# A change to a kernel

A Trainium2 kernel in Tile. Each change is traced through the code before it is run; then its result is given, and at the end why.

## The reference

~~~python
import numpy as np
import jax
import jax.numpy as jnp
def _softmax(x, axis=-1):
    return jax.nn.softmax(x, axis=axis)
def _gelu(x):
    return jax.nn.gelu(x, approximate=True)
def _silu(x):
    return jax.nn.silu(x)
def _sigmoid(x):
    return jax.nn.sigmoid(x)
def _layernorm(x, axis=-1, eps=1e-05):
    m = jnp.mean(x, axis=axis, keepdims=True)
    v = jnp.var(x, axis=axis, keepdims=True)
    return (x - m) / jnp.sqrt(v + eps)
def _scatter_add(tgt, idx, src, axis=0):
    return tgt.at[idx].add(src)
def _segment_sum(src, seg, n):
    return jax.ops.segment_sum(src, seg, n)
kernel_name = 'mk_gnn_preln_d1_gnn_r16_14283c'
def setup_inputs(seed: int=0):
    np.random.seed(seed)
    _w = jnp.asarray
    def _rec_inputs():
        import jax
        import jax.numpy as jnp
        _gk = jax.random.key(seed)
        x = -0.000202 + 1 * jax.random.normal(jax.random.fold_in(_gk, 1), (6250, 128), jnp.float32)
        src = jax.random.randint(jax.random.fold_in(_gk, 2), (200000,), 0, 6250, jnp.int32)
        dst = jnp.minimum((6250 * jax.random.uniform(jax.random.fold_in(_gk, 3), (200000,)) ** 2.0).astype(jnp.int32), 99999)
        _o = jnp.argsort(dst, stable=True)
        src = src[_o]
        dst = dst[_o]
        return (x, src, dst)
    x, src, dst = _rec_inputs()
    def _L0_gnn_setup():
        import jax, jax.numpy as jnp
        import numpy as np
        N = 3125
        E = 50000
        DIN = 128
        H = 256
        DOUT = 128
        NEG_SLOPE = 0.01
        def _lin(key, din, dout):
            return jax.random.normal(key, (din, dout), jnp.float32) * (1.0 / np.sqrt(din))
        def _sage_conv(x, src, dst, Wl, bl, Wr):
            agg = jax.ops.segment_max(x[src], dst, num_segments=x.shape[0])
            agg = jnp.where(jnp.isfinite(agg), agg, 0.0)
            return agg @ Wl + bl + x @ Wr
        key = jax.random.key(seed)
        ks = jax.random.split(key, 10)
        return {'x': jax.random.normal(ks[0], (N, DIN), jnp.float32), 'edge_index': jax.random.randint(ks[1], (2, E), 0, N, dtype=jnp.int64), 'Wl1': _lin(ks[2], DIN, H), 'bl1': jnp.zeros((H,), jnp.float32), 'Wr1': _lin(ks[3], DIN, H), 'Wl2': _lin(ks[4], H, H), 'bl2': jnp.zeros((H,), jnp.float32), 'Wr2': _lin(ks[5], H, H), 'Wl3': _lin(ks[6], H, DOUT), 'bl3': jnp.zeros((DOUT,), jnp.float32), 'Wr3': _lin(ks[7], H, DOUT)}
    _L0_gnn_all = _L0_gnn_setup()
    _L0_gnn_in = {k: v for k, v in _L0_gnn_all.items() if k in ('Wl1', 'bl1', 'Wr1', 'Wl2', 'bl2', 'Wr2', 'Wl3', 'bl3', 'Wr3')}
    del _L0_gnn_all
    return {'x': x, 'src': src, 'dst': dst, 'L0_gnn_Wl1': _L0_gnn_in['Wl1'], 'L0_gnn_bl1': _L0_gnn_in['bl1'], 'L0_gnn_Wr1': _L0_gnn_in['Wr1'], 'L0_gnn_Wl2': _L0_gnn_in['Wl2'], 'L0_gnn_bl2': _L0_gnn_in['bl2'], 'L0_gnn_Wr2': _L0_gnn_in['Wr2'], 'L0_gnn_Wl3': _L0_gnn_in['Wl3'], 'L0_gnn_bl3': _L0_gnn_in['bl3'], 'L0_gnn_Wr3': _L0_gnn_in['Wr3']}
def reference(x, src, dst, L0_gnn_Wl1, L0_gnn_bl1, L0_gnn_Wr1, L0_gnn_Wl2, L0_gnn_bl2, L0_gnn_Wr2, L0_gnn_Wl3, L0_gnn_bl3, L0_gnn_Wr3):
    import jax
    import jax.numpy as jnp
    def _L0_gnn_ref(x, edge_index, Wl1, bl1, Wr1, Wl2, bl2, Wr2, Wl3, bl3, Wr3):
        import jax, jax.numpy as jnp
        import numpy as np
        N = 3125
        E = 50000
        DIN = 128
        H = 256
        DOUT = 128
        NEG_SLOPE = 0.01
        def _lin(key, din, dout):
            return jax.random.normal(key, (din, dout), jnp.float32) * (1.0 / np.sqrt(din))
        def _sage_conv(x, src, dst, Wl, bl, Wr):
            agg = jax.ops.segment_max(x[src], dst, num_segments=x.shape[0])
            agg = jnp.where(jnp.isfinite(agg), agg, 0.0)
            return agg @ Wl + bl + x @ Wr
        src, dst = (edge_index[0], edge_index[1])
        h = jax.nn.leaky_relu(_sage_conv(x, src, dst, Wl1, bl1, Wr1), NEG_SLOPE)
        h = jax.nn.leaky_relu(_sage_conv(h, src, dst, Wl2, bl2, Wr2), NEG_SLOPE)
        h = jax.nn.leaky_relu(_sage_conv(h, src, dst, Wl3, bl3, Wr3), NEG_SLOPE)
        return h
    edge_index = jnp.stack([src, dst])
    h = jnp.maximum(_layernorm(x, axis=-1), 0.0)
    x = x + _L0_gnn_ref(h, edge_index, L0_gnn_Wl1, L0_gnn_bl1, L0_gnn_Wr1, L0_gnn_Wl2, L0_gnn_bl2, L0_gnn_Wr2, L0_gnn_Wl3, L0_gnn_bl3, L0_gnn_Wr3)
    return x
_drawn_inputs = setup_inputs
def setup_inputs(seed=0):
    import zlib
    import numpy as np
    out = dict(_drawn_inputs(seed))
    spreads = {'L0_gnn_bl1': (0.0, 0.27), 'L0_gnn_bl2': (0.0, 0.1), 'L0_gnn_bl3': (0.0, 0.285)}
    factors = {}
    for name, (base, spread) in spreads.items():
        noise = np.random.default_rng([zlib.crc32(name.encode()), seed]).standard_normal(out[name].shape)
        drawn = base * np.exp(spread * noise) if base else spread * noise
        out[name] = jnp.asarray(drawn.astype(out[name].dtype))
    for name, factor in factors.items():
        out[name] = (out[name] * factor).astype(out[name].dtype)
    return out
~~~

## The kernel

This version passes the check below. Parts that the changes do not touch are left out, as marked.

~~~python
import itertools
from contextlib import ExitStack
import concourse.bass as bass
import concourse.tile as tile
from concourse import mybir
from concourse._compat import with_exitstack
from concourse.masks import make_identity
F32 = mybir.dt.float32
F32R = mybir.dt.float32r
BF16 = mybir.dt.bfloat16
I32 = mybir.dt.int32
I16 = mybir.dt.int16
U8 = mybir.dt.uint8
I8 = mybir.dt.int8
AF = mybir.ActivationFunctionType
# ... lines 16 to 21 stand in the diff
R = 127
T = 1573
CUT = 64
CB = 32
# ... lines 26 to 47 stand in the diff
    nc = tc.nc
    N, D = x.shape
    (E,) = src.shape
    H = Wl1.shape[1]
    assert D == P and H == 2 * P and Wl3.shape[1] == D
    NT = -(-N // R)
    NG = NT // 2
    TAIL = N - (NT - 1) * R
    assert NT == 50 and 2 * P <= 256
    FULL = E // T
    REST = E - FULL * T
    assert FULL == P - 1 and 0 < REST and E + P <= P * T
# ... lines 60 to 81 stand in the diff
        return {"n": NARROW, "m": MIDDLE, "w": WIDE + [None] * NV}[w][i]
    TILES = [[tile_of(u) for u in units] for units in GROUPS]
    LISTS = (GROUPS[0], GROUPS[2], GROUPS[1], GROUPS[3], GROUPS[4])
    NL = len(LISTS)
    LISTED = {u: (k, i) for k, units in enumerate(LISTS) for i, u in enumerate(units)}
    assert all(len(CAPS[k]) == len(LISTS[k]) and CAPS[k][0] < DEEP[k] for k in range(NL))
    dram = ctx.enter_context(tc.tile_pool(name="dram", bufs=1, space=bass.MemoryType.DRAM))
    const = ctx.enter_context(tc.tile_pool(name="const", bufs=1))
    psum = ctx.enter_context(tc.tile_pool(name="psum", bufs=1, space=bass.MemoryType.PSUM))
    main = ExitStack()
    keep = main.enter_context(tc.tile_pool(name="keep", bufs=1))
    node = main.enter_context(tc.tile_pool(name="node", bufs=1))
    ring = main.enter_context(tc.tile_pool(name="ring", bufs=1))
    fields = ExitStack()
    edge = fields.enter_context(tc.tile_pool(name="edge", bufs=1, side="right"))
# ... lines 97 to 122 left out
    first = setup.enter_context(tc.tile_pool(name="first", bufs=1))
    samples = first.tile([NS, 4], I32, name="samples")
    nc.sync.dma_start(samples, dst.rearrange("(p k w) -> p k w", k=4, w=WIN)[:, :, 0])
    srci = first.tile([P, T], I32, tag="ends", name="srci")
# ... lines 127 to 133 left out
    iota_f = const.tile([P, P], F32, name="iota_f")
    nc.gpsimd.iota(iota_f, pattern=[[1, P]], base=0, channel_multiplier=0,
                   allow_small_or_imprecise_dtypes=True)
# ... lines 137 to 170 left out
    before = const.tile([P, P], F32, name="before")
    nc.vector.tensor_scalar(before, iota_f, part_f, None, op0=OP.is_gt)
# ... lines 173 to 205 left out
    tot_s = first.tile([P, NT], F32, name="tot_s")
    nc.vector.tensor_copy(tot_s, below_p[:, 0, :])
    win_f = first.tile([P, NT], F32, name="win_f")
    nc.vector.tensor_tensor_scan(win_f, ones[:, :NT], tot_s, -1.0, op0=OP.mult, op1=OP.add)
# ... lines 210 to 212 left out
    win_i = first.tile([P, NT], I32, name="win_i")
    nc.vector.tensor_copy(win_i, win_f)
    nc.vector.tensor_scalar(node_f, node_f, -0.5, None, op0=OP.add)
    c_i = first.tile([P, T], I32, tag="c_i", name="c_i")
# ... lines 217 to 229 stand in the diff
    nc.vector.tensor_scalar(slope, used, SLOPE, None, op0=OP.mult)
    cap = const.tile([P, 1], F32, name="cap")
    nc.vector.tensor_scalar(cap, used, 2.0, -1.0, op0=OP.mult, op1=OP.add)
    nc.vector.tensor_scalar(cap, cap, BIG, None, op0=OP.mult)
    low = const.tile([P, 1], F32, name="low")
    nc.vector.tensor_scalar(low, used, -1.0, BIG, op0=OP.add, op1=OP.mult)
# ... lines 236 to 239 left out
    def ln_stats(b):
        st = first.tile([P, XB, 6], F32, tag="st", name="st", bufs=2)
# ... lines 242 to 266 left out
    def ln_pairs(b):
        h, pr, hT = hs[b % 2], prs[b], hTb[b % 2]
# ... lines 269 to 328 left out
    def sorted_check():
        shift = first.tile([P, P], F32, name="shift")
        nc.vector.tensor_scalar(shift, iota_f, part_f, 1.0, op0=OP.subtract, op1=OP.is_equal)
        ends_n = first.tile([P, 2], F32, name="ends_n")
        nc.vector.tensor_scalar(ends_n[:, 0:1], dsti[:, T - 1 :], 1.0, None, op0=OP.add)
        nc.vector.tensor_scalar(ends_n[:, 1:2], dsti[:, 0:1], 1.0, None, op0=OP.add)
        last_p = psum.tile([P, 1], F32, tag="tr", name="last_p")
        nc.tensor.matmul(last_p, shift, ends_n[:, 0:1], start=True, stop=True)
        falls = first.tile([P, T], F32, tag="c_i", name="falls")
        nc.vector.tensor_tensor(falls[:, 1:], dsti[:, 1:], dsti[:, : T - 1], op=OP.is_lt)
        nc.vector.reduce_sum(bad[:, 1:2], falls[:, 1:], axis=AX.X)
        nc.vector.tensor_tensor(bad[:, 0:1], ends_n[:, 1:2], last_p, op=OP.is_lt)
# ... lines 341 to 347 left out
        nc.vector.tensor_scalar(upto, iota_f, part_f, None, op0=OP.is_ge)
# ... lines 349 to 377 left out
    picked = [edge.tile([P, len(LISTS[k]), DEEP[k]], I16, name=f"picked{k}") for k in range(NL)]
# ... lines 379 to 382 left out
    def list_consts():
        for k in range(NL):
            m = DEEP[k]
            nc.vector.tensor_scalar(down[k], iota_f[:, : m + 1], -1.0, float(m), op0=OP.mult, op1=OP.add)
            reach = min(CAPS[k][0] + 4 * PACK[k], m - 1)
            most = [0 if v > reach else P * sum(c >= v for c in CAPS[k]) or FEW for v in range(m, 0, -1)]
            for n, g in itertools.groupby(range(m), key=lambda i: most[i]):
                g = list(g)
                nc.vector.memset(lim[k][:, g[0] : g[-1] + 1], float(n))
# ... lines 392 to 395 left out
        assert [u for u in us] == [(w, i + j) for j in range(len(us))]
# ... lines 397 to 407 left out
    def slots_of(us):
        w, i = us[0]
        if w == "n":
            return CB
        if w == "m":
            return CUT_B
        return CUT if w == "w" and i < NW else CUT_V
# ... lines 415 to 422 left out
    def mask_rows(us, S):
# ... lines 424 to 426 left out
        nc.vector.tensor_tensor(
            past, iota_f[:, None, :W].to_broadcast([P, n, W]), count_of(us)[:, :, None].to_broadcast([P, n, W]),
            op=OP.is_ge,
        )
        nc.vector.scalar_tensor_tensor(r[:, :, :W], past, float(PAST), r[:, :, :W], op0=OP.mult, op1=OP.max)
    def flag_rows(us, S):
        n, W = len(us), width_of(us)
        r = rows_of(us)
        wide, virtual = us[0][0] != "n", us[0][0] == "w" and us[0][1] >= NW
        J = slots_of(us)
        b = S(3, I32, n, J)
# ... lines 438 to 446 stand in the diff
            repeated(seen, b, J)
            if not virtual:
# ... lines 449 to 455 stand in the diff
        one_less = slice(0, J - 1)
        if virtual:
            left, seen = S(0, I32, n, J), S(1, I32, n, J)
            for t in (o, b):
                nc.vector.memset(t[:, :, J - 1 :], 0)
            nc.vector.tensor_tensor(left, o, b, op=OP.bitwise_or)
            repeated(seen, o, J)
            repeated(seen, b, J)
            nc.vector.tensor_tensor(b, b, o, op=OP.bitwise_or)
            nc.vector.tensor_tensor(o, left, b, op=OP.bitwise_xor)
            x = rows_of([("x", i - NW) for _, i in us])
# ... lines 467 to 472 left out
        if W > J:
            nc.vector.tensor_scalar(f[:, :, J:], r[:, :, J:W], float(PAST), float(LEAF), op0=OP.is_lt, op1=OP.mult)
            nc.vector.tensor_tensor(r[:, :, J:W], r[:, :, J:W], f[:, :, J:], op=OP.add)
    def pick_rows(k, i0, us, S):
        n, W, m = len(us), width_of(us), DEEP[k]
        whole = S(0, F32, n, W)
        nc.vector.tensor_copy(whole, rows_of(us)[:, :, :W])
        top = S(2, F32, n, m)
        for i in range(n):
            for o in range(0, m, 8):
                nc.vector.max(out=top[:, i, o : o + 8], in_=whole[:, i, :])
                if o + 8 < m:
# ... lines 485 to 491 stand in the diff
    def rank_rows(k, S, pool):
        n, V = len(LISTS[k]), DEEP[k] + 1
        eq, run = S(0, F32, V, n), S(2, F32, V, n)
# ... lines 495 to 497 left out
        nc.vector.tensor_tensor_scan(
            run.rearrange("p v n -> p (v n)"), ones[:, 0:1].to_broadcast([P, V * n]), eq.rearrange("p v n -> p (v n)"),
            0.0, op0=OP.mult, op1=OP.add,
        )
        sums = pool.tile([P, 3, max(DEEP) + 1], F32, tag="sums", name="sums")
# ... lines 503 to 511 left out
        at = pool.tile([P, len(LISTS[0])], F32, tag="rank_f", name="rank_f")
# ... lines 513 to 536 left out
    gap_t = const.tile([P, PAUSE], F32, name="gap_t")
# ... lines 538 to 546 left out
    def load_ell(k):
        n = len(LISTS[k])
        rows = picks[k].rearrange("(p q) m -> p q m", q=n)
        nc.sync.dma_start(ell[k], rows)
        for c in range(4):
            at = min(CAPS[k][0] + c * PACK[k], DEEP[k] - PACK[k])
            nc.sync.dma_start(deep[k][c * FEW : (c + 1) * FEW, :], rows[:FEW, 0, at : at + PACK[k]])
    last_i = keep.tile([P, VT], I32, name="last_i")
    mask_v = keep.tile([P, NV * P], BF16, name="mask_v")
    def virtual():
# ... lines 557 to 577 left out
        nc.tensor.matmul(v_p, before, nrow, start=True, stop=False)
# ... lines 579 to 604 left out
        has = first.tile([P, VT], F32, name="has_v")
        nc.vector.tensor_scalar(has, nrow, 1.0, None, op0=OP.min)
        starts = first.tile([P, VT, NV * P], BF16, tag="pr0", name="starts", bufs=2)
        for c in range(VT):
# ... lines 609 to 611 left out
        st_p = psum.tile([P, 2, 512], F32, tag="pg", name="st_p", bufs=3)
        for h in range(2):
            to = min(512, NV * P - h * 512)
            for c in range(VT):
# ... lines 616 to 621 stand in the diff
        nc.vector.tensor_tensor(pos_i, of_p[:, :, 0], by_row, op=OP.add)
        nc.vector.tensor_tensor(rem, of_p[:, :, 1], by_row, op=OP.subtract)
        nc.vector.tensor_tensor(rem, rem, of_p[:, :, 2], op=OP.min)
        nc.vector.tensor_scalar(
            mask_v, st_p.rearrange("p h c -> p (h c)")[:, : NV * P], -2.0, 1.0, op0=OP.mult, op1=OP.add
        )
        nc.vector.tensor_scalar(mask_v, mask_v, BIG, None, op0=OP.mult)
        last = first.tile([P, VT], F32, name="last")
        nc.vector.scalar_tensor_tensor(last, ve, -float(NV * P + 1), has, op0=OP.add, op1=OP.mult)
        nc.vector.tensor_scalar(last, last, 0.0, float(NV * P), op0=OP.min, op1=OP.add)
        nc.vector.tensor_copy(last_i, last)
        beyond = first.tile([P, VT], F32, name="beyond")
        nc.vector.tensor_scalar(beyond, ve, float(NV * P), None, op0=OP.is_gt)
        nc.vector.reduce_sum(over[:, NL : NL + 1], beyond, axis=AX.X)
    def window_check():
        for i, (c0, c1, n) in enumerate(
            ((26, NT, WINDOW[0]), (11, 26, WINDOW[1]), (VT, 11, 2 * CUT))
        ):
# ... lines 640 to 653 stand in the diff
            nc.vector.tensor_tensor(t[:, :, :, :w], t[:, :, :, :w], t[:, :, :, w : 2 * w], op=OP.min)
        nc.vector.tensor_reduce(
# ... lines 656 to 665 stand in the diff
        i = 0
        while i < n:
            k = next(k for k, units in enumerate(PLANES) if us[i] in units)
            m = 1
# ... lines 670 to 676 stand in the diff
                nc.tensor.transpose(p[:, c, :], v[:, i + c, :], ident_b)
            part = v8[:, i * P : (i + m) * P]
            nc.scalar.copy(part.rearrange("g (c k) -> g c k", k=P), p[:, :m, :])
            nc.sync.dma_start(idx[k][:, at * P : (at + m) * P], part)
            stored[k] += m * P
            i += m
    BATCH = 5
    assert NG % BATCH == 0
    def load_w(w, name, pool):
        k = w.shape[0] // P
# ... lines 687 to 705 stand in the diff
        nc.vector.tensor_sub(b3[:, 2, :FO], rest[:, :FO], b3[:, 1, :FO])
        t = const.tile([3, FO], BF16, name=f"bias3_{i}")
        for k in range(3):
            nc.sync.dma_start(t[k : k + 1, :], b3[:, k, :FO])
        bias3.append(t)
    sizes = (2400, 1200, 1200, 1200)
    scratch = [
        first.tile([P, n], F32, tag=tag, name=f"scratch{i}", bufs=1 + (i == 0))
        for i, (n, tag) in enumerate(zip(sizes, ("pr0", "hs0", "hs1", "hTb0")))
    ]
    def view(flat, dt, a, b):
        n = a * b // (2 if dt == I16 else 1)
        v = flat[:, :n]
        return (v if dt == F32 else v.bitcast(dt)).rearrange("p (a b) -> p a b", b=b)
    def S_first(i, dt, a, b):
        return view(scratch[i], dt, a, b)
    own = first.tile([P, 1], F32, name="own")
    nc.vector.scalar_tensor_tensor(own, part_f, 1.0, used, op0=OP.add, op1=OP.mult)
    own_b = keep.tile([P, 4], U8, name="own_b")
    nc.vector.tensor_copy(own_b, own.to_broadcast([P, 4]))
# ... lines 726 to 732 stand in the diff
    places(0, 26)
    for i in range(24, NN):
        row(("n", i))
    for i in range(NM):
# ... lines 737 to 755 stand in the diff
        n = len(LISTS[k]) * P
        nc.sync.dma_start(s[n : n + 1, :], floor[:, :f])
        nc.sync.dma_start(s[n + 1 :, :], zeros[:, :f])
    for f, s in joined.items():
        nc.sync.dma_start(s[NV * P :, :], zeros[:, :f])
    def halves(layer, a, h):
        F = widths[layer]
        K = F // P
# ... lines 764 to 766 left out
        hT = hTs[a % len(hTs)]
        nc.scalar.copy(hT[:, :K, :R], hT_p[:, :, :R])
        nc.sync.dma_start(across[layer][a, :, :], hT[:, :K, :].rearrange("p k f -> p (k f)"))
# ... lines 770 to 778 stand in the diff
    for h in h_ts:
        nc.vector.memset(h, -BIG)
    hTs = [node.tile([P, 2, P], F32, name=f"hT{i}") for i in range(3)]
    for hT in hTs:
        nc.vector.memset(hT[:, :, R:], 0.0)
# ... lines 784 to 786 left out
    def load_idx(b, layer, k, gs):
        n, w = len(gs), IW[k]
        assert stored[k] == w and n * w <= max(IW)
        t = work.tile([P, max(IW)], U8, tag="idx", name="idx_sb", bufs=IDX)
        g0 = min(gs)
# ... lines 792 to 800 left out
    def load_pair(layer, n, g):
        F = widths[layer]
        pr = work.tile([P, 2, 2, F], F32R, tag="pair", name="pair_sb", bufs=3)
        nc.sync.dma_start(pr.bitcast(F32), pair_of(layer, g))
        pair_q[layer, n, g] = pr
    def parts_of(k):
        units = PLANES[k]
        for i0 in range(0, len(units), HOT // P):
# ... lines 809 to 820 left out
        at = of + (c + (odd if s else 0)) * P
# ... lines 822 to 829 left out
    def products(step, s, p):
        layer, k, g, (_, w, c, odd_u), n = step
        alone = odd_u is not None
        pr = pair_q[layer, n, g]
        K = widths[layer] // P
        c0, pw, _ = next(q for q in parts_of(k) if q[0] <= c < q[0] + q[1] // P)
# ... lines 836 to 849 left out
    def maxima(step, s, p, acc):
        layer, k, g, (c, w, _, odd_u), _ = step
        units = PLANES[k]
# ... lines 853 to 867 left out
    class Listed:
# ... lines 869 to 879 left out
        def release(self, t):
            q, j = self.seq[t]
            if j % self.n:
                return
            assert here_now[0] >= listed_at[self.k]
            n = min(self.n, self.long(q) - j)
            self.lets[q, j // self.n] = let = ring.tile([P, 4], I32, tag="let", name="let", bufs=14)
            of = ell[self.k][:, q, j : j + n] if q >= 0 else deep[self.k][:, j : j + n]
            nc.scalar.activation(let[:, :n], of, AF.Identity, scale=1.0)
        def gather(self, t):
            q, j = self.seq[t]
            b, i = divmod(j, self.B)
            if i == 0:
                self.tiles[q, b] = ring.tile([P, self.B, self.F], F32, tag="g", name="g", bufs=RING)
            if j % self.n == self.n - 1 or j == self.long(q) - 1:
                let = self.lets.pop((q, j // self.n))
            else:
                let = self.lets[q, j // self.n]
            nc.gpsimd.indirect_dma_start(
# ... lines 899 to 905 stand in the diff
            m = self.long(q)
            if i < self.B - 1 and j < m - 1:
                return
            base = self.tiles[q, 0]
            if b:
                g = self.tiles.pop((q, b))
# ... lines 912 to 931 left out
    class Node:
# ... lines 933 to 957 left out
        def merge(self):
            K = self.K
# ... lines 960 to 968 left out
        def linear(self):
            layer, a, K, FO = self.layer, self.a, self.K, self.FO
            z_p = psum.tile([P, FO], F32, tag="z", name="z_p")
            nc.tensor.matmul(z_p, ones_b, bias3[layer], start=True, stop=False)
            for i in range(K):
                nc.tensor.matmul(z_p, self.hT[:, i, :], wr[layer][:, i, :], start=False, stop=False)
# ... lines 975 to 991 stand in the diff
                    nc.sync.dma_start(out[a * R + p0 : a * R + p1, :], s[p0:p1, :FO])
        def turn(self):
            if self.layer < 2:
                self.pr = halves(self.layer + 1, self.a, self.h)
        def rest(self):
            if self.layer < 2:
                keep_halves(self.layer + 1, self.a, self.h, self.pr)
    class Joined:
        def __init__(self, layer, acc):
            self.layer, self.acc = layer, acc
            self.F = widths[layer]
# ... lines 1003 to 1011 left out
        def merge(self, v):
            K = self.K
# ... lines 1014 to 1021 left out
        def send(self, v):
            K, F = self.K, self.F
# ... lines 1024 to 1042 left out
    for layer in range(3):
# ... lines 1044 to 1062 left out
    at_pair = {q: i for i, q in enumerate(order)}
    agenda = {}
    def plan(t, rank, f):
        agenda.setdefault((t, rank), []).append(f)
    LET, TURN, MAXIMA, ROWS, REST, LINEAR, MERGE, SOONER, GATHER, FETCH = range(10)
    LEAD = 2
    accs = {}
    def S_acc(i, dt, a, b):
        return view(acc_t[i // 2][:, 1, i % 2 * 12 * P :], dt, a, b)
    chores = []
    here_now, listed_at = [0], {0: 0}
# ... lines 1074 to 1080 stand in the diff
                chores.append((1.2 * (DEEP[k] // 4), lambda k=k, i0=i0 + i, p=part[i : i + 4]: pick_rows(k, i0, p, S_acc)))
            i0 += len(part)
        chores.append((7, lambda: rank_rows(k, S_acc, made)))
        for i in range(0, len(us), 4):
            chores.append((0, lambda i=i: [send_row(k, j) for j in range(i, min(i + 4, len(us)))]))
        def load():
            load_ell(k)
            listed_at[k] = here_now[0]
# ... lines 1089 to 1101 stand in the diff
    late_lookups(GROUPS[VIRT], 0)
    late_lookups(GROUPS[VIRT], 1)
    late_lookups(EXTRA, 0)
    late_lookups(EXTRA, 1)
# ... lines 1106 to 1112 stand in the diff
    stops.append((len(chores), 92, 125))
    late_rows(4)
    late_lookups(GROUPS[4], 0)
    stops.append((len(chores), 125, 150))
    def delay(layer, t):
        return DELAY[layer] - (0 if layer else 4 if t < 92 else 2 if t < 150 else 0)
    def heavy(layer, t):
        if layer:
            return WIDER if steps[t][3][3] is not None else 1.0
        return next((1.0 + w for w, until in zip(SLOWER, (58, 92, 150)) if t < until), 1.0)
    def spread(jobs, t0, t1):
        whole, done = sum(c for c, _ in jobs), 0.0
        for c, f in jobs:
            plan(t0 + int((t1 - t0) * done / whole), MAXIMA, f)
            done += c
    i0 = 0
    for i1, t0, t1 in stops:
        spread(chores[i0:i1], t0, t1)
        i0 = i1
    DELAY = (8, 6, 6)
    SOON = 4
# ... lines 1134 to 1140 stand in the diff
        whens = []
        for part, t0, t1 in ((lists_, max(b0 + 2, rows_at) if layer else EARLY, end - 1 - SOON),):
            total = [0.0]
            for t in range(t0, t1):
                total.append(total[-1] + heavy(layer, t))
            n = sum(len(li.seq) for li in part)
            t = 0
            for i in range(n):
                while total[t + 1] <= total[-1] * i / n:
                    t += 1
                whens.append(t0 + t)
# ... lines 1152 to 1158 stand in the diff
                i += 1
            done_at.append(at)
        gap = (2, 3, 3)[layer]
        def begin(key, make):
            def f():
                accs[key] = make()
                accs[key].fetch()
            return f
        def stages(ta, key, make, after=(3, 4, 5, 6)):
            plan(ta, FETCH, begin(key, make))
# ... lines 1169 to 1178 left out
        key = (layer, "joined")
        def start(key=key, layer=layer):
# ... lines 1181 to 1190 left out
        t, waiting = 0, [(layer, None, a) for a in range(VT)]
        for k, every in ((0, 1 if layer == 0 else 2), (1, 1 if layer == 0 else 2), (3, 1)):
            for i in range(len(GROUPS[k]) - 1, -1, -1):
                t = max(t, ready(k, i))
                while waiting and t >= virtual_at:
                    a = waiting[0][2]
                    stages(t, waiting.pop(0), lambda layer=layer, a=a: Node(layer, None, a, None))
# ... lines 1198 to 1200 left out
        assert not waiting
# ... lines 1202 to 1210 left out
    def make_hots(t, most):
        while jobs_h and most and live[0] < HOTS and jobs_h[0][0] <= t + LOOK:
            most -= 1
            _, b, job = jobs_h.pop(0)
            load_until(least_block.pop(0))
            for i in range(b, b + 3):
                set_apart(i)
            one_hot(*job)
# ... lines 1219 to 1229 stand in the diff
    made = making.enter_context(tc.tile_pool(name="made", bufs=1, side="right"))
    acc_t = [work.tile([P, 2, n * P], F32, name=f"acc{i}") for i, n in enumerate((24, 8 + 19 + 4))]
    ACC = ((0, 0), (1, 8), (1, 0), (1, 19), (1, 27))
    for q in order[:2]:
        load_pair(*q)
    before_ = None
    for t in range(max(max(agenda)[0] + 1, len(steps) + 1)):
        here = None
        here_now[0] = t
        live[0] -= done_with.pop(0)
        done_with.append(0)
# ... lines 1241 to 1246 left out
        if t < len(steps):
            st = steps[t]
            layer, k, _, _, _ = st
# ... lines 1250 to 1290 left out
def general_path(tc, psum, dram, const, x, src, dst, wl, wr, bias, ones, ident, iota_f, part_f, upto, out):
    nc = tc.nc
    N, D = x.shape
    (E,) = src.shape
    H = wl[0].shape[2]
    NA = -(-N // P)
    FULL = E // T
    REST = E - FULL * T
    with tc.tile_pool(name="all", bufs=1) as edges, tc.tile_pool(name="each", bufs=2) as work:
        srci = edges.tile([P, T], I32, name="g_srci")
# ... lines 1301 to 1315 left out
        nc.vector.tensor_scalar(below, iota_f, part_f, None, op0=OP.is_lt)
# ... lines 1317 to 1440 left out
        for layer in range(3):
            F = tables[layer].shape[1]
            K, FO = wl[layer].shape[1:]
# ... lines 1444 to 1477 left out
            for a in range(NA):
# ... lines 1479 to 1486 left out
                z_p = psum.tile([P, FO], F32, tag="z", name="g_z_p")
# ... lines 1488 to 1514 left out
_OUTS = [((6250, 128), "float32")]
def kernel(**inputs):
# ... lines 1517 to 1523 left out
    for name in _INS:
        a = _np.ascontiguousarray(inputs[name])
        arrays[f"in_{name}_dram"] = a
        args.append(
            nc.dram_tensor(f"in_{name}_dram", a.shape, _mybir.dt.from_np(a.dtype), kind="ExternalInput").ap()
        )
    for i, (shape, dtype) in enumerate(_OUTS):
        dt = _mybir.dt.from_np(_np.dtype(dtype))
        args.append(nc.dram_tensor(f"out_{i}_dram", shape, dt, kind="ExternalOutput").ap())
# ... lines 1533 to 1535 left out
    got = tuple(r.results[0][f"out_{i}_dram"] for i in range(len(_OUTS)))
    return got[0]
~~~

## The check

Each version is built for the chip and then run in the instruction-level simulator with its race detector on. The run must end, and the outputs must be finite and agree with the reference within bounds. A version can fail by a data race, a semaphore race, a deadlock, NaN or inf, wrong values, a read of memory that it has not written, or a refusal by the build. The simulator fills memory that was never written with NaN and refuses most reads of bytes that still belong to an earlier tile. Tile gives a tile its slot at its first write; tiles of one tag take their slots in the order in which the code first writes them, while other ready work may be reordered; a deadlock over slots is found when the kernel is built. The race detector takes semaphore waits and drains, with what follows from them, as order. Queue order serves between TensorE's matmuls and transposes, except in the row-tile case below; on another engine it does not order a compute instruction's write after an earlier compute instruction's read, whatever the distance. It also counts as data races, when nothing orders them, two engines on one PSUM bank and 32-partition quadrant, reads included; two matmuls from different row tiles of one tiling mode into one bank and quadrant; and two Pool instructions in which different Q7 cores both read or both write the same 16 partitions, the cores being counted from each operand's start partition. A wait on an engine's compute instruction covers its earlier compute instructions. Most reads of SBUF or PSUM bytes last written under another tensor's name are refused, padding included.

## Change 1, to the kernel above

~~~diff
--- before.py
+++ after.py
@@ -16,6 +16,7 @@
 OP = mybir.AluOpType
 AX = mybir.AxisListType
 P = 128
+FAR = 2 * P
 BIG = 2.0**127
 EPS = 1e-5
 SLOPE = 0.01
@@ -26,22 +27,24 @@
 CUT_B = 48
 WIN = 400
 LEAF = 1 << 14
-VT, NV, CUT_V = 3, 6, 96
+VT, NV, CUT_V = 3, 5, 104
 CAPS = (
-    (13, 11, 10, 9, 8, 8, 7, 7, 6, 6, 6, 6, 5, 5, 5, 4, 4, 4, 3, 3, 3, 2, 2, 1),
-    (26, 22, 18, 13, 9, 5),
-    (14, 11, 10, 8, 7, 7, 6, 5, 4, 4, 3),
-    (33, 24, 20, 17, 15, 13, 11, 9),
-    (14, 10, 8, 6),
+    (13, 11, 10, 9, 8, 8, 7, 7, 6, 6, 6, 5, 5, 5, 4, 4, 4, 4, 3, 3, 2, 2, 1, 1),
+    (29, 23, 18, 13, 9),
+    (16, 12, 11, 10, 9, 8, 7, 6, 5, 5, 3),
+    (30, 23, 19, 16, 14, 12, 10, 8),
+    (14, 10, 8, 5),
 )
-DEEP = (24, 40, 24, 48, 24)
+DEEP = (24, 40, 32, 48, 24)
 PACK = (3, 3, 3, 4, 3)
 FEW = P // 4
 WINDOW = (48, 64)
 HOT, HOTS = 1024, 6
 AHEAD, IDX = 4, 6
-EARLY = 8
+EARLY = 2
+FIRST = 24
 PAUSE = 300
+SPARE = 2
 @with_exitstack
 def kernel_body(ctx: ExitStack, tc: tile.TileContext, x, src, dst,
                     Wl1, bl1, Wr1, Wl2, bl2, Wr2, Wl3, bl3, Wr3, out):
@@ -60,22 +63,24 @@
     assert E % (4 * WIN) == 0
     NS = E // (4 * WIN)
     widths = (D, H, H)
-    PAST = NG << 8
-    assert NT * P <= PAST and PAST + NT * P < LEAF
+    PAST = NG * 2 * FAR
+    assert NT * FAR <= PAST < LEAF and LEAF + PAST < 1 << 15
     WIDE = list(range(VT, 11))
-    NARROW = list(range(26, NT)) + list(range(22, 26))
-    MIDDLE = list(range(11, 22))
+    NARROW = list(range(26, NT)) + list(range(22, 26)) + list(range(19, 22))
+    MIDDLE = list(range(11, 19))
     NW, NN, NM = len(WIDE), len(NARROW), len(MIDDLE)
     VIRT = 2
     GROUPS = (
         [("n", i) for i in range(24)],
-        [("m", i) for i in range(NM)],
+        [("m", i) for i in range(NM)] + [("n", i) for i in range(28, NN)],
         [("w", NW + v) for v in range(NV)],
         [("w", i) for i in range(NW)],
         [("n", i) for i in range(24, 28)],
     )
     EXTRA = [("x", v) for v in range(NV)]
-    PLANES = [units + (EXTRA[4:] + EXTRA[:4] if k == VIRT else []) for k, units in enumerate(GROUPS)]
+    EC = (2 * NV) % 4
+    assert 4 < NV < 8 and 2 * NV - EC == 8
+    PLANES = [units + (EXTRA[EC:] + EXTRA[:EC] if k == VIRT else []) for k, units in enumerate(GROUPS)]
     STARTS = ((0, 40, 25, 53, 60), (0, 10, 0, 19, 28), (0, 10, 0, 19, 28))
     def tile_of(u):
         w, i = u
@@ -217,13 +222,17 @@
     nc.vector.tensor_scalar(c_i, srci, 129, 64, op0=OP.mult, op1=OP.add)
     nc.vector.tensor_scalar(c_i, c_i, 14, None, op0=OP.arith_shift_right)
     scol = first.tile([P, T], I16, name="scol")
-    nc.vector.scalar_tensor_tensor(scol, c_i, 1.0, srci, op0=OP.add, op1=OP.add)
+    nc.vector.tensor_scalar(c_i, c_i, float(FAR - R), 1.0, op0=OP.mult, op1=OP.add)
+    nc.vector.tensor_tensor(scol, c_i, srci, op=OP.add)
     nc.sync.dma_start(cols, scol)
     singly = cols.rearrange("p t -> (p t)").rearrange("(a b) -> a b", b=1)
     dsti = first.tile([P, T], I32, tag="ends", name="dsti")
     nc.vector.memset(dsti[96:, REST:], N)
     lanes(nc.sync, dsti, dst, ((0, 96), (96, 112), (112, FULL)))
     nc.sync.dma_start(dsti[FULL:, :REST], dst[FULL * T :].rearrange("(o t) -> o t", o=1))
+    bias = [const.tile([1, b.shape[0]], F32, name=f"b{i + 1}") for i, b in enumerate((bl1, bl2, bl3))]
+    for t, b in zip(bias, (bl1, bl2, bl3)):
+        nc.scalar.dma_start(t, b.rearrange("(o f) -> o f", o=1))
     used = const.tile([P, 1], F32, name="used")
     nc.vector.tensor_scalar(used, part_f, float(R), None, op0=OP.is_lt)
     slope = const.tile([P, 1], F32, name="slope")
@@ -438,9 +447,9 @@
         if wide:
             ri, g, o, seen = (S(i, I32, n, J) for i in (0, 1, 2, 1))
             nc.vector.tensor_copy(ri, r[:, :, :J])
-            nc.vector.tensor_scalar(g, ri, 8, None, op0=OP.arith_shift_right)
+            nc.vector.tensor_scalar(g, ri, 9, None, op0=OP.arith_shift_right)
             nc.vector.tensor_tensor(b, one[:, None, :].to_broadcast([P, n, J]), g, op=OP.logical_shift_left)
-            nc.vector.tensor_scalar(o, ri, 24, 31, op0=OP.logical_shift_left, op1=OP.arith_shift_right)
+            nc.vector.tensor_scalar(o, ri, 23, 31, op0=OP.logical_shift_left, op1=OP.arith_shift_right)
             nc.vector.tensor_tensor(o, o, b, op=OP.bitwise_and)
             nc.vector.tensor_tensor(b, b, o, op=OP.bitwise_xor)
             repeated(seen, o, J)
@@ -449,7 +458,7 @@
                 nc.vector.tensor_tensor(b[:, :, : J - 1], b[:, :, : J - 1], o[:, :, : J - 1], op=OP.bitwise_or)
         else:
             g, seen = (S(i, I32, n, J) for i in (1, 1))
-            nc.vector.tensor_scalar(g, r[:, :, :J], 1.0 / 256, -0.499, op0=OP.mult, op1=OP.add)
+            nc.vector.tensor_scalar(g, r[:, :, :J], 1.0 / (2 * FAR), -0.499, op0=OP.mult, op1=OP.add)
             nc.vector.tensor_tensor(b, one[:, None, :].to_broadcast([P, n, J]), g, op=OP.logical_shift_left)
             repeated(seen, b, J)
         f = S(0, I16, n, W)
@@ -485,7 +494,10 @@
                     nc.vector.match_replace(
                         out=whole[:, i, :], in_to_replace=top[:, i, o : o + 8], in_values=whole[:, i, :], imm_value=0.0
                     )
-        nc.vector.tensor_scalar(picked[k][:, i0 : i0 + n, :], top, -float(LEAF), 0.0, op0=OP.add, op1=OP.max)
+        pick, off = picked[k][:, i0 : i0 + n, :], S(1, I16, n, m)
+        nc.vector.tensor_scalar(pick, top, -float(LEAF), 0.0, op0=OP.add, op1=OP.max)
+        nc.vector.tensor_scalar(off, pick, 1.0 / FAR, -0.499, op0=OP.mult, op1=OP.add)
+        nc.vector.scalar_tensor_tensor(pick, off, -float(FAR - P), pick, op0=OP.mult, op1=OP.add)
         there = S(0, F32, n, m)
         nc.vector.tensor_scalar(there, top, float(LEAF), None, op0=OP.is_ge)
         nc.vector.reduce_sum(left_n[k][:, i0 : i0 + n], there, axis=AX.X)
@@ -616,6 +628,7 @@
                 nc.tensor.matmul(
                     st_p[:, h, :to], ones_h, starts[:, c, h * 512 : h * 512 + to], start=(c == 0), stop=(c == VT - 1)
                 )
+        yield
         by_row = first.tile([P, NV], F32, name="by_row")
         nc.vector.tensor_scalar(by_row, iota_f[:, :NV], float(P), part_f, op0=OP.mult, op1=OP.add)
         nc.vector.tensor_tensor(by_row, by_row, of_p[:, :, 2], op=OP.mult)
@@ -640,14 +653,19 @@
             t = first.tile([P, NT], F32, name="past_window")
             nc.vector.tensor_scalar(t[:, : c1 - c0], count_n[:, c0:c1], float(n), None, op0=OP.is_gt)
             nc.vector.reduce_sum(over[:, NL + 1 + i : NL + 2 + i], t[:, : c1 - c0], axis=AX.X)
-    def expand(us, J, g0, s, least, S):
+    def expand(us, J, g0, s, S, area=0):
         n = len(us)
         r = rows_of(us)
-        t = S(0, I16, BATCH * n, J).rearrange("p (i u) j -> p i u j", i=BATCH)
+        wide = us[0][0] != "n"
+        t = S(area, I16, BATCH * n, J).rearrange("p (i u) j -> p i u j", i=BATCH)
         for i in range(BATCH):
-            nc.vector.tensor_scalar(
-                t[:, i, :, :], r[:, :, :J], ((g0 + i) << 8) | (s << 7), None, op0=OP.bitwise_xor
-            )
+            a = 2 * (g0 + i) + s
+            if wide:
+                nc.scalar.activation(t[:, i, :, :], r[:, :, :J], AF.Abs, bias=keys[:, a : a + 1], scale=1.0)
+            else:
+                nc.vector.tensor_scalar(t[:, i, :, :], r[:, :, :J], a * FAR, None, op0=OP.bitwise_xor)
+        return t
+    def shrink(t, us, J, g0, least):
         w = J
         while w % 4 == 0 and w > 8:
             w //= 2
@@ -656,10 +674,17 @@
             least.rearrange("p u g -> p g u")[:, g0 : g0 + BATCH, :], t[:, :, :, :w], op=OP.min, axis=AX.X
         )
     turns = itertools.cycle(("tr", "z"))
+    areas = itertools.cycle(range(4))
+    keys = keep.tile([P, NT], F32, name="keys")
+    nc.vector.tensor_scalar(keys, iota_f[:, :NT], -float(FAR), None, op0=OP.mult)
     stored = [0] * len(GROUPS)
     def lookups(us, least, s, pool, tags=("v", "v8")):
         n = len(us)
         wide = us[0][0] != "n"
+        if not wide:
+            less = pool.tile([P, n, NG], I16, tag=tags[0] + "_less", name="less")
+            nc.vector.tensor_scalar(less, least, float(FAR), float(P - FAR), op0=OP.is_ge, op1=OP.mult)
+            nc.vector.tensor_add(least, least, less)
         v = pool.tile([P, n, NG], BF16, tag=tags[0], name="v", bufs=1 + (tags[0] == "v"))
         nc.vector.scalar_tensor_tensor(v, least, float(P if wide else 2 * P), least, op0=OP.is_lt, op1=OP.mult)
         v8 = pool.tile([NG, n * P], U8, tag=tags[1], name="v8")
@@ -670,7 +695,7 @@
             while i + m < n and m < 8 and us[i + m] in PLANES[k]:
                 m += 1
             if us[i] in EXTRA:
-                m = min(m, 4 - us[i][1] % 4)
+                m = min(m, (EC if us[i][1] < EC else NV) - us[i][1])
             at = PLANES[k].index(us[i]) + (len(PLANES[k]) if s else 0)
             p = psum.tile([NG, 8, P], BF16, tag=next(turns), name="lk_p")
             for c in range(m):
@@ -687,19 +712,15 @@
         t = pool.tile([P, k, w.shape[1]], F32, name=name)
         nc.sync.dma_start(t, w.rearrange("(k p) f -> p k f", p=P))
         return t
-    def load_b(b, name, pool):
-        t = pool.tile([1, b.shape[0]], F32, name=name)
-        nc.sync.dma_start(t, b.rearrange("(o f) -> o f", o=1))
-        return t
-    wr, wl, bias, bias3 = [], [], [], []
+    wr, wl, bias3 = [], [], []
     def load_layer(i, keep_in):
         wr.append(load_w((Wr1, Wr2, Wr3)[i], f"wr{i + 1}", keep_in))
         wl.append(load_w((Wl1, Wl2, Wl3)[i], f"wl{i + 1}", keep_in))
     def load_bias(i, pool):
         b = bias[i]
         FO = b.shape[1]
-        rest = pool.tile([1, H], F32, tag="rest", name="rest")
-        b3 = pool.tile([1, 3, H], BF16, tag="b_parts", name="b_parts")
+        rest = pool.tile([1, H], F32, tag="rest", name="rest", bufs=3)
+        b3 = pool.tile([1, 3, H], BF16, tag="b_parts", name="b_parts", bufs=3)
         nc.vector.tensor_copy(b3[:, 0, :FO], b)
         nc.vector.tensor_sub(rest[:, :FO], b, b3[:, 0, :FO])
         nc.vector.tensor_copy(b3[:, 1, :FO], rest[:, :FO])
@@ -726,7 +747,10 @@
     last_b = keep.tile([P, 1], F32, name="last_b")
     nc.vector.memset(last_b, -127.0)
     L0 = LISTS[0]
-    bias.extend(load_b(b, f"b{i + 1}", const) for i, b in enumerate((bl1, bl2, bl3)))
+    for i in range(3):
+        load_bias(i, first)
+    sorted_check()
+    list_consts()
     for i0 in (0, 12):
         mask_rows(L0[i0 : i0 + 12], S_first)
         flag_rows(L0[i0 : i0 + 12], S_first)
@@ -737,19 +761,21 @@
         row(("m", i))
     for i in range(NW):
         row(("w", i))
-    list_consts()
-    least = first.tile([P, len(L0), NG], I16, name="least_a")
-    for g0 in range(0, NG, BATCH):
-        expand(L0, CB, g0, 0, least, S_first)
-    lookups(L0, least, 0, first, ("looked", "looked8"))
+    window_check()
     for i0 in (0, 12):
         pick_rows(0, i0, L0[i0 : i0 + 12], S_first)
     rank_rows(0, S_first, first)
     for i in range(len(L0)):
         send_row(0, i)
-    virtual()
+    rest_v = virtual()
+    next(rest_v)
+    least = first.tile([P, len(L0), NG], I16, name="least_a")
+    for g0 in range(0, NG, BATCH):
+        shrink(expand(L0, CB, g0, 0, S_first), L0, CB, g0, least)
+    next(rest_v, None)
     for v in range(NV):
         row(("w", NW + v))
+    lookups(L0, least, 0, first, ("looked", "looked8"))
     for layer in range(3):
         nc.sync.dma_start(tables[layer][0:1, :], floor[:, : widths[layer]])
     for (f, k), s in best.items():
@@ -770,9 +796,13 @@
         pr = node.tile([P, 2, H], F32R, tag="pr", name="pr", bufs=3)
         nc.scalar.copy(pr[:, 0, :F], h[:, :F])
         return pr
+    paused = [0]
+    def in_place(out, a, b):
+        nc.gpsimd.tensor_tensor(out, a, b, op=OP.subtract)
+        paused[0] += SPARE
     def keep_halves(layer, a, h, pr):
         F = widths[layer]
-        nc.vector.tensor_sub(pr[:, 1, :F], h[:, :F], pr[:, 0, :F].bitcast(F32))
+        in_place(pr[:, 1, :F], h[:, :F], pr[:, 0, :F].bitcast(F32))
         nc.sync.dma_start(pairs[layer][a // 2][:, a % 2, :, :], pr[:, :, :F].bitcast(F32))
     h_ts = [node.tile([P, H], F32, name=f"h{i}") for i in range(3)]
     turn_h = [0]
@@ -899,7 +929,10 @@
                 out=self.tiles[q, b][:, i, :], out_offset=None, in_=tables[self.layer],
                 in_offset=bass.IndirectOffsetOnAxis(ap=let[:, j % self.n : j % self.n + 1], axis=0),
             )
-            nc.gpsimd.memset(gap_t, 0.0)
+            if paused[0]:
+                paused[0] -= 1
+            else:
+                nc.gpsimd.memset(gap_t, 0.0)
         def maximum(self, t):
             q, j = self.seq[t]
             b, i = divmod(j, self.B)
@@ -975,17 +1008,18 @@
             for i in range(K):
                 nc.tensor.matmul(z_p, self.m[:, i, :], wl[layer][:, i, :], start=False, stop=(i == K - 1))
             self.s = s = node.tile([P, H], F32, tag="s", name="s", bufs=2)
-            nc.scalar.copy(s[:R, :FO], z_p[:R, :])
+            self.h = b = h_ts[turn_h[0] % len(h_ts)]
+            turn_h[0] += 1
+            nc.scalar.activation(s[:R, :FO], z_p[:R, :], AF.Relu)
+            nc.scalar.activation(b[:R, :FO], z_p[:R, :], AF.Relu, scale=-SLOPE)
         def rows(self):
-            layer, a, FO, s = self.layer, self.a, self.FO, self.s
+            layer, a, FO, s, h = self.layer, self.a, self.FO, self.s, self.h
             if layer < 2:
-                self.h = h = h_ts[turn_h[0] % len(h_ts)]
-                turn_h[0] += 1
-                nc.vector.scalar_tensor_tensor(h[:R, :FO], s[:R, :FO], SLOPE, s[:R, :FO], op0=OP.mult, op1=OP.max)
+                in_place(h[:R, :FO], s[:R, :FO], h[:R, :FO])
                 nc.sync.dma_start(tables[layer + 1][1 + a * P : 1 + (a + 1) * P, :], h)
                 return
             n = min(R, N - a * R)
-            nc.vector.scalar_tensor_tensor(s[:R, :FO], s[:R, :FO], SLOPE, s[:R, :FO], op0=OP.mult, op1=OP.max)
+            in_place(s[:R, :FO], s[:R, :FO], h[:R, :FO])
             nc.vector.tensor_add(s[:n, :FO], s[:n, :FO], self.xt[:n, :])
             for p0, p1 in ((0, min(n, 112)), (112, n)):
                 if p1 > p0:
@@ -1074,7 +1108,8 @@
     def late_rows(k):
         us = LISTS[k]
         i0 = 0
-        for part in (us,):
+        for _, part in itertools.groupby(us, key=lambda u: u[0]):
+            part = list(part)
             chores.append((2.5, lambda part=part: mask_rows(part, S_acc)))
             chores.append((6 if part[0][0] == "n" else 18, lambda part=part: flag_rows(part, S_acc)))
             for i in range(0, len(part), 4):
@@ -1089,13 +1124,17 @@
         chores.append((0, load))
     def late_lookups(us, s):
         got = {}
+        J = slots_of(us)
         for g0 in range(0, NG, BATCH):
             def part(g0=g0):
                 if g0 == 0:
-                    got[0] = made.tile([P, len(us), NG], I16, tag="least", name="least", bufs=2)
-                expand(us, slots_of(us), g0, s, got[0], S_acc)
+                    got["least"] = made.tile([P, len(us), NG], I16, tag="least", name="least", bufs=2)
+                    got[0] = expand(us, J, 0, s, S_acc, next(areas))
+                if g0 + BATCH < NG:
+                    got[g0 + BATCH] = expand(us, J, g0 + BATCH, s, S_acc, next(areas))
+                shrink(got.pop(g0), us, J, g0, got["least"])
             chores.append((.7 * len(us), part))
-        chores.append((2, lambda: lookups(us, got[0], s, made)))
+        chores.append((2, lambda: lookups(us, got["least"], s, made)))
     stops = []
     late_rows(1)
     late_rows(2)
@@ -1106,7 +1145,8 @@
     stops.append((len(chores), 0, 58))
     late_rows(3)
     for s in range(2):
-        late_lookups(GROUPS[1], s)
+        late_lookups(GROUPS[1][:NM], s)
+    late_lookups(GROUPS[1][NM:], 0)
     stops.append((len(chores), 58, 92))
     for s in range(2):
         late_lookups(GROUPS[3], s)
@@ -1134,7 +1174,7 @@
     WIDER = 1.25
     SLOWER = (0.9, 0.9, 0.4)
     rows_at = 1
-    plan(EARLY // 2, LET, lambda: load_ell(0))
+    plan(0, LET, lambda: load_ell(0))
     for layer in range(3):
         b0, end = begins[layer], begins[layer + 1]
         lists_ = [Listed(layer, k) for k in range(NL)]
@@ -1152,7 +1192,7 @@
         done_at, i, at = [], 0, 0
         for k, li in enumerate(lists_):
             for t in range(len(li.seq)):
-                plan(max(whens[i] - LEAD, 0), LET, lambda li=li, t=t: li.release(t))
+                plan(max(whens[i] - LEAD, 0) if layer or k or t >= FIRST else 0, LET, lambda li=li, t=t: li.release(t))
                 plan(whens[i], GATHER, lambda li=li, t=t: li.gather(t))
                 at = max(at, whens[i] + (SOON if k == NL - 1 else delay(layer, whens[i])))
                 plan(at, MAXIMA, lambda li=li, t=t: li.maximum(t))
@@ -1219,11 +1259,7 @@
             if b in kept:
                 nc.scalar.dma_start(*kept.pop(b))
     LOOK = 6
-    sorted_check()
     load_layer(0, const)
-    for i in range(3):
-        load_bias(i, first)
-    window_check()
     setup.close()
     work = main.enter_context(tc.tile_pool(name="work", bufs=1))
     making = ExitStack()
~~~

### Trace

1. Hunks in order.
 - Constants: `FAR`=256, `NV`=5, `CUT_V`=104, new `CAPS`/`DEEP`, `EARLY`=2, `FIRST`=24, `SPARE`=2.
 - `PAST`, NARROW/MIDDLE, GROUPS[1] and `EC` change.
 - `scol` gets a new code; the biases load early on the scalar queue.
 - `flag_rows` shifts by 9 and 23; `pick_rows` decodes through `off`.
 - `virtual` becomes a generator; `expand` splits off `shrink` and uses ScalarE Abs with `keys`.
 - `lookups` gains `less`; `load_bias` gets bufs=3.
 - `sorted_check`, `list_consts`, `window_check` and the L0 lookup move.
 - Pool subtractions replace two DVE forms; gap memsets are sometimes skipped.
 - `linear` makes two Relus, one into `h_ts`.
 - `late_rows`, `late_lookups` and the early releases change.

2. Code of an edge. `c_i*129+1+src` with src=127c+p gives 256c+p+1. The floor holds at the edges: src=126 gives 16318>>14=0, 127 gives 16447>>14=1, 6222 gives 802702>>14=48, 6223 gives 802831>>14=49. The largest code is below 12800=PAST. LEAF+PAST=29184 fits int16, so both asserts hold.

3. Flags. Bits 9 and up are the pair; bit 8 is the half, and `<<23` then `>>31` spreads bit 8. The narrow form is r/512-0.499: r=512g+1 gives g-0.497, r=512g+383 gives g+0.249, PAST gives 24.501, which becomes 25. All round to the right pair.

4. Narrow minimum. `r ^ (a*FAR)` with even a leaves p+1 or 256+p+1 on a match and at least 512 otherwise, since 25^g is nonzero for g up to 24. `less` takes 128 from values of at least 256, giving 129..255 for the odd half. A miss stays at 384 or more, above `2 * P`. The bytes match the old ones.

5. Wide minimum. |r-256a| is 1..127 on a match. Does the previous tile alias? It gives |pos-256|, 129 to 255, not below P=128; the next tile gives 257 up. PAST against a=49 gives 256. A flagged value stays at 3841 or more. `keys` has 50 columns and a reaches 2*24+1=49; it is written before any wide call. ScalarE with a [P,1] fp32 bias, int16 SBUF in and out, is an allowed form.

6. Pick. `pick/256-0.499` rounds to c for pos 1..127 and to 0 for a zero; pick-128c is 128c+p+1, the table row `1 + a * P + p`. `off` sits in area 1, while `top` is in 2 and `whole` in 0.

7. Lists and planes. CAPS lengths are 24, 5, 11, 8, 4 against GROUPS[0], [2], [1], [3], [4]: equal. DEEP entries are multiples of 8 above CAPS[k][0]. EC=2: the plane is w8..w12, x2..x4, then x0, x1. In `lookups(EXTRA)`, i=0 takes m=2 at plane 8 and i=2 takes m=3 at plane 5. GROUPS[1] stores 8+8+3=19 planes, with odd ones at 11..18. The definition of IW and the odd handling are left out; whether `stored[k] == w` sees 19 planes for a mixed group cannot be read. `count_of` and `width_of` for n28..n30 are left out as well.

8. Scratch areas in `late_lookups`. Area 1 is 3072-1536=1536 floats. Wide needs 5*8*64/2=1280, virtual 5*5*104/2=1300, middle 5*8*48/2=960, all within. L0 needs 1920, but uses `S_first` area 0 of 2400. Can an expanded area be overwritten before its shrink? One lookup has at most two pending and takes areas in turn; the last part drains before `late_rows` uses the areas. 104 halves to 52, then 26, where the loop stops; fine for the final reduce.

9. The generator. `scratch0` and `starts` share tag pr0 with two buffers, and `scratch0` now lives past `starts`. Each takes one slot and no later pr0 tile is printed, so no cycle shows. Areas 1 to 3 (tags hs0, hs1, hTb0) have no use after `rank_rows`, so tiles of those tags in the omitted lines would not block. `of_p` is held over the yield, but only `expand` and `shrink` run there; `lookups`, which needs tr and z, comes after the second `next`. `st_p` is written over 512+128=640 columns, exactly what `mask_v` reads.

10. Moved checks. `sorted_check` reads `dsti`, loaded before; its `falls` takes tag c_i after `scol` was made. `window_check` follows `places(0, 26)`, and L0 masks already read the other counts. `bias` tiles are filled by the scalar queue before `load_bias`, and Tile adds the waits.

11. Activation by parts. relu(z)-relu(-0.01z) equals leaky relu for both signs. `h` row 127 keeps -BIG, since only `[:R]` is written. The subtraction is on Pool with SBUF operands only, starting at partition 0, so each core keeps its own partitions; the Trainium skill's page on GPSIMD forbids only PSUM. `pr[:, 1]` is F32R written by Pool, elementwise as DVE did.

12. Does claiming `h_ts` in `linear` overwrite a tile still needed by `turn` or `rest`? With nodes one step apart and `after=(3, 4, 5, 6)`, linear is plausibly at +4 and rest at +6; the third successor's linear is at +7, and REST ranks before LINEAR. The exact mapping is in lines left out, but three buffers leave a step of room.

13. Early gathers. `load_ell(0)` is planned at (0, LET) before the releases. The 24 released entries are 3 deep ones and then q-major if the left-out seq is so: 3+13+8, at up to four per `let`, 7 tiles under 14 buffers. List 1 starts near gather 137 of about 503, around step 48, and its load lands near step 15; list 2 loads near 35 and is needed near 80. The listed_at assert holds. A skipped `gap_t` memset removes no data, since nothing reads `gap_t`.

14. Space. `first` grows by about 5 KiB for the bias parts and 1.2 KiB for `less`; in `keep`, `keys` adds 200 B and `mask_v` gives up 256 B, and some of its tiles are left out. No total can be formed.

15. Weighing. No printed line yields a fault. The riskiest new access is the write of `h_ts` in `linear` ahead of older `turn`/`rest` reads, held by the three-tile rotation and the rank order LINEAR after REST. What remains is unseen: IW for the mixed group, the tags in `virtual`, and the space in `first`. The forecast is a pass.

Verdict before the run: it passes the check (chance of passing: 72 in 100).

### Result

The version passed the check. It also gave the right result on a Trainium2 chip.

## Why change 1 passed

A near version gave wrong values:

~~~text
output 0 (6250, 128): relative error 5.463e-02 (under 2e-2 is asked for); farthest at (2986, 61): 6.449195384979248 for 8.998093605041504
~~~

From that version to this one (the hunks that bear on the fault; 20 others are left out):

~~~diff
--- before.py
+++ after.py
@@ -646,9 +654,9 @@
             nc.vector.tensor_scalar(t[:, : c1 - c0], count_n[:, c0:c1], float(n), None, op0=OP.is_gt)
             nc.vector.reduce_sum(over[:, NL + 1 + i : NL + 2 + i], t[:, : c1 - c0], axis=AX.X)
-    def expand(us, J, g0, s, S):
+    def expand(us, J, g0, s, S, area=0):
         n = len(us)
         r = rows_of(us)
         wide = us[0][0] != "n"
-        t = S(next(areas) if wide else 0, I16, BATCH * n, J).rearrange("p (i u) j -> p i u j", i=BATCH)
+        t = S(area, I16, BATCH * n, J).rearrange("p (i u) j -> p i u j", i=BATCH)
         for i in range(BATCH):
             a = 2 * (g0 + i) + s
@@ -1112,7 +1130,7 @@
                 if g0 == 0:
                     got["least"] = made.tile([P, len(us), NG], I16, tag="least", name="least", bufs=2)
-                    got[0] = expand(us, J, 0, s, S_acc)
+                    got[0] = expand(us, J, 0, s, S_acc, next(areas))
                 if g0 + BATCH < NG:
-                    got[g0 + BATCH] = expand(us, J, g0 + BATCH, s, S_acc)
+                    got[g0 + BATCH] = expand(us, J, g0 + BATCH, s, S_acc, next(areas))
                 shrink(got.pop(g0), us, J, g0, got["least"])
             chores.append((.7 * len(us), part))
~~~

The easiest place to break is the read-ahead in `late_lookups`. Each part but the last calls `expand` for batch `g0 + BATCH` before `shrink(got.pop(g0), ...)`, so two expanded batches are live at once. In this version each late call takes its own area through `next(areas)`, whatever the group, and `t = S(area, I16, BATCH * n, J)` uses it. In the passing kernel one `expand` call both wrote and reduced its batch, so a single area 0 was enough.

The near version took `next(areas) if wide else 0`. A late narrow group therefore wrote batch `g0 + 5` over batch `g0` before the minimum was taken. Batches 0, 5, 10 and 15 were reduced from the next batch's codes; only batch 20 was right.

One late narrow group is `GROUPS[4]`, n24 to n27, which are tiles 22 to 25. This version has a second, `GROUPS[1][NM:]`, n28 to n30 or tiles 19 to 21; whether the near version had it too is not printed. The message's worst row, 2986, lies in tile 23 (2921 to 3047). Its 6.449 against 8.998 fits a maximum that missed its winning source.

The views share one scratch tile and Tile adds the waits that keep DVE's accesses to it in order, so the values are finite and no race arises. The rule comes from the code; the message names no instruction, so the tie is by row and by the differing lines.

The trace in hindsight. Step 8 decided it: "at most two pending and takes areas in turn". Its sizes recount: 1280, 1300 and 960 floats fit 1536, and L0's 1920 fits 2400. It did not say that narrow groups need the rotation too.

Step 11, "forbids only PSUM", is false: the Trainium skill's GPSIMD page also warns that consecutive Pool instructions do not order different Q7 cores. These operands start at partition 0, so each core keeps its own partitions and the closure stands.

Step 15 named `h_ts` as the riskiest access; the near run points at the expand areas. Step 12 guessed the stage mapping ("plausibly"). Steps 7, 9, 13 and 14 leaned on left-out lines. The pass settles the 19 planes, the slots in `virtual`, and the space.

To carry over. When a change splits produce and consume so that the next batch is expanded before the last is reduced, check for every group kind, narrow as well as wide, that both live batches have separate scratch areas.
